# A change to a kernel

A Trainium2 kernel in raw Bass. Each change is traced through the code before it is run; then its result is given, and at the end why.

## The inputs

From the reference program:

~~~python
kernel_name = 'mk_perceiver_d2_seqx_r8_4ee57b'
~~~

The reference program's inputs, by name, type and shape:

~~~text
x: float32 [16, 64, 256]
ctx_512: float32 [16, 128, 64]
L0_xattn_Wq: float32 [2048, 256]
L0_xattn_w_kc_q: float32 [16, 128, 192]
L0_xattn_w_kc_kv: float32 [16, 128, 64]
L0_xattn_W_qr: float32 [16, 192, 64]
L0_xattn_W_kr: float32 [16, 64, 64]
L0_xattn_Wo: float32 [256, 2048]
L0_attn_c_attn_w: float32 [256, 768]
L0_attn_c_attn_b: float32 [768]
L0_attn_c_proj_w: float32 [256, 256]
L0_attn_c_proj_b: float32 [256]
L0_attn_cam_gate: float32 [128]
L0_attn_cam_w0: float32 [1]
L0_attn_cam_w1: float32 [1]
L0_ffn_w_gate: float32 [1024, 256]
L0_ffn_w_up: float32 [1024, 256]
L0_ffn_w_down: float32 [256, 1024]
L0_ffn_ln_weight: float32 [1024]
L1_xattn_Wq: float32 [2048, 256]
L1_xattn_w_kc_q: float32 [16, 128, 192]
L1_xattn_w_kc_kv: float32 [16, 128, 64]
L1_xattn_W_qr: float32 [16, 192, 64]
L1_xattn_W_kr: float32 [16, 64, 64]
L1_xattn_Wo: float32 [256, 2048]
L1_attn_W_Q: float32 [16, 256, 128]
L1_attn_b_Q: float32 [16, 128]
L1_attn_W_K: float32 [16, 256, 128]
L1_attn_b_K: float32 [16, 128]
L1_attn_W_V: float32 [16, 256, 128]
L1_attn_b_V: float32 [16, 128]
L1_attn_W_O: float32 [16, 128, 256]
L1_attn_b_O: float32 [256]
L1_ffn_w_gating: float32 [2, 256, 1024]
L1_ffn_w_linear: float32 [1024, 256]
~~~

## The kernel

This version passes the check below. Parts that the changes do not touch are left out, as marked.

~~~python
from contextlib import ExitStack
import numpy as np
import concourse.bass as bass
from concourse import mybir
ALU = mybir.AluOpType
ACT = mybir.ActivationFunctionType
AX = mybir.AxisListType
F32 = mybir.dt.float32
F16 = mybir.dt.float16
BF16 = mybir.dt.bfloat16
F8 = mybir.dt.float8e4
P = 128
B, S, D = 16, 64, 256
L, DC, DCQ, R, K = 128, 64, 192, 64, 128
H = 16
PAIRS = H // 2
TILES = B * S // P
# ... lines 18 to 20 left out
FFN = 1024
# ... lines 22 to 24 left out
QUANT_MAX = 127.0
ROUND = 1.5 * 2.0 ** 23
BIG = 3.0e38
# ... lines 28 to 31 left out
def wait(eng, sem, value):
    if isinstance(value, int) and value <= 0:
        return
    eng.wait_ge(sem, value)
# ... lines 36 to 41 left out
        mm = nc.tensor.matmul(out, lhs, rhs, start=(n == 0), stop=(n == last))
# ... lines 43 to 45 left out
def normalise_steps(nc, g, tag, first_bank=6, store=None):
# ... lines 47 to 51 left out
    TWOS = TILES // 2
    def statistics(dve, q):
        group = range(q * TH, (q + 1) * TH)
        dve.drain()
        for t in group:
            nc.vector.bn_stats(m.all_stats[:, t, :], m.x[:, t, :])
        dve.drain()
        for t in group:
            nc.vector.bn_aggr(m.all_moments[:, t, :], m.all_stats[:, t, :])
        dve.drain()
        rows = slice(q * TH, (q + 1) * TH)
        nc.vector.tensor_scalar(m.all_var[:, rows], m.all_moments[:, rows, 1], LN_EPS, None,
                                ALU.add).then_inc(moments_done, 1)
    def rstd(pool, q):
        pool.wait_ge(moments_done, q + 1)
        rows = slice(q * TH, (q + 1) * TH)
# ... lines 68 to 70 left out
    def scale(dve, q):
        dve.wait_ge(rstd_done, q + 1)
        for t in range(q * TH, (q + 1) * TH):
            nc.vector.tensor_scalar(m.all_xn[:, t, :], m.x[:, t, :], m.all_moments[:, t, 0:1],
                                    m.all_rstd[:, t:t + 1], ALU.subtract, ALU.mult).then_inc(normed, 1)
    def transpose(pe, k):
        pe.wait_ge(normed, 2 * k + 2)
        wait(pe, hi_done if store else lo_done, k - 1)
        for j in range(2):
            for c in range(CC):
                mm = nc.tensor.transpose(turn[k % 2][:, c, j, :], m.all_xn[:, 2 * k + j, c * P:(c + 1) * P],
                                         m.ident[:])
        mm.then_inc(turned, 1)
    def high(act, k):
# ... lines 85 to 87 left out
        else:
            nc.scalar.activation(m.xt_hi[:, :, 2 * k:2 * k + 2, :], turn[k % 2], ACT.Copy).then_inc(hi_done, 1)
# ... lines 90 to 96 left out
    def vector(dve):
        statistics(dve, 0)
        statistics(dve, 1)
        scale(dve, 0)
        scale(dve, 1)
        if not store:
            lows(dve)
    def lows(dve):
        for k in range(TWOS):
            low(dve, k)
    def tensor(pe):
        for k in range(TWOS):
            transpose(pe, k)
    def scalar(act):
        for k in range(TWOS):
            high(act, k)
    ln = Fields()
    ln.statistics, ln.scale, ln.lows = statistics, scale, lows
    ln.gpsimd, ln.vector, ln.tensor, ln.scalar = gpsimd, vector, tensor, scalar
    ln.ready, ln.ready_count = hi_done if store else lo_done, TWOS
    return ln
def rotate_keys_steps(nc, g, own):
# ... lines 119 to 121 left out
    kv_loaded, rotated = g.sem("kv_loaded"), g.sem("kv_rotated")
    kv_turned, kv_hi, kv_lo = g.sem("kv_turned"), g.sem("kv_hi"), g.sem("kv_lo")
# ... lines 124 to 127 left out
    def gpsimd(pool):
# ... lines 129 to 132 left out
        for out, first, table in ((m.kv2[:, :, 0, :], kv[:], cos),
                                  (crossed[:, :, 0:hd], kv[:, :, hd:DC], sin[:, :, 0:hd]),
                                  (crossed[:, :, hd:DC], kv[:, :, 0:hd], sin[:, :, hd:DC])):
            nc.gpsimd.tensor_tensor(out=out, in0=first, in1=table, op=ALU.mult).then_inc(rotated, 1)
        pool.wait_ge(rotated, 3)
        nc.gpsimd.tensor_tensor(out=m.kv2[:, :, 0, :], in0=m.kv2[:, :, 0, :], in1=crossed[:],
# ... lines 139 to 162 stand in the diff
    return keys
def pair_loop(eng, step):
    step(0, 0, 0, True)
    step(1, 1, 0, True)
    with eng.Fori(1, PAIRS // 2 - 1) as i:
        step(2 * i, 0, i, True)
        step(2 * i + 1, 1, i, True)
    step(PAIRS - 2, 0, PAIRS // 2 - 1, True)
    step(PAIRS - 1, 1, PAIRS // 2 - 1, False)
def latent_query_steps(nc, g, tag, done, first_bank, products=1):
# ... lines 173 to 175 left out
    def high(act, n, u, half):
        act.wait_ge(done, products * (2 * n + half + 1))
        src = g.bank[first_bank + half][:].rearrange("p (b s) -> p b s", b=BH)
        for e in range(2):
            nc.scalar.activation(m.q_stack[0:HD, half * BH:(half + 1) * BH, 2 * n + e, :],
                                 src[e * HD:(e + 1) * HD], ACT.Copy).then_inc(hi_done, 1)
    def low(dve, n, u, half):
        dve.wait_ge(hi_done, 2 * (2 * n + half) + 2)
        src = g.bank[first_bank + half][:].rearrange("p (b s) -> p b s", b=BH)
        for e in range(2):
            at = (slice(half * BH, (half + 1) * BH), 2 * n + e)
# ... lines 187 to 191 left out
def prepare_attention_weights(nc, g, own):
    m, a = g.m, g.a
    raw = own.enter_context(nc.sbuf_tensor("raw_attn", [P, CC, 3 * D], F32))
# ... lines 195 to 206 left out
    def split(pool):
        pool.wait_ge(loaded, 16)
        nc.gpsimd.tensor_scalar(m.attn_w_hi[:], raw[:], 1.0, 0.0, ALU.mult, ALU.add).then_inc(stepped, 1)
# ... lines 210 to 218 left out
def ternary_weight_steps(nc, g, own):
# ... lines 220 to 229 left out
    def round_weights(pool):
# ... lines 231 to 238 left out
        after(nc.gpsimd.partition_all_reduce(size_all[:], size[:], P, bass.bass_isa.ReduceOp.add))
        after(nc.gpsimd.tensor_scalar(m.ffn_mean[:], size_all[:], 1.0 / (FFN * D), None, ALU.mult))
        after(nc.gpsimd.tensor_scalar(m.ffn_mean[:], m.ffn_mean[:], QUANT_EPS, None, ALU.max))
        after(nc.gpsimd.tensor_tensor(out=inverse[:], in0=m.ffn_mean[:], in1=minus_one[:], op=ALU.pow))
        for k in range(3):
            raw = m.raw_ffn[:, k, :]
            after(nc.gpsimd.tensor_scalar(raw, raw, inverse[:, k:k + 1], ROUND, ALU.mult, ALU.add))
            after(nc.gpsimd.tensor_scalar(raw, raw, -ROUND, 1.0, ALU.add, ALU.mult))
# ... lines 247 to 251 left out
def cross_project_plain(nc, g):
    m, a = g.m, g.a
    Q2 = DCQ // 2
    with ExitStack() as own:
        def sb(name, shape, dt):
            return own.enter_context(nc.sbuf_tensor(name, shape, dt))
# ... lines 258 to 265 left out
        a_done, a_kept = g.sem("p0_a_done"), g.sem("p0_a_kept")
        b_done, b_kept = g.sem("p0_b_done"), g.sem("p0_b_kept")
        m_done, m_hi, m_lo = g.sem("p0_m_done"), g.sem("p0_m_hi"), g.sem("p0_m_lo")
        o_done, o_kept = g.sem("p0_o_done"), g.sem("p0_o_kept")
        q_done = g.sem("p0_q_done")
        lat = latent_query_steps(nc, g, "p0", q_done, 4)
        bank_a = g.bank[0][0:Q2, 0:4 * DC].rearrange("p (h c d) -> p h c d", h=2, c=2)
        bank_b = g.bank[1][:, 0:2 * DC].rearrange("p (h d) -> p h d", h=2)
# ... lines 274 to 279 stand in the diff
        x_loaded, ident_loaded = g.sem("x_loaded"), g.sem("ident_loaded")
        block = own.enter_context(nc.Block())
        @block.gpsimd
        def _(pool):
            nc.gpsimd.memset(m.minus_half[:], -0.5).then_inc(g.fixed, 1)
            pool.wait_ge(g.fixed, 1)
            ln.gpsimd(pool)
            keys.gpsimd(pool)
            prep.split(pool)
        @block.sync
        def _(sp):
            x_in = a["x"].rearrange("(t p) d -> p t d", p=P)
            for q in range(2):
                rows = slice(q * TH, (q + 1) * TH)
                sp.dma_start(m.x[:, rows, :], x_in[:, rows, :]).then_inc(x_loaded, 16)
            sp.dma_start(m.ident[:], a["ident"]).then_inc(ident_loaded, 16)
            def step(n, u, i, more):
# ... lines 297 to 301 left out
                if isinstance(n, int) and n == 1:
                    keys.sync(sp)
# ... lines 304 to 307 left out
        def _(pe):
            def multiply_a(n, u, i):
                pe.wait_ge(loaded[u], 16 * LOADS * (i + 1))
                wait(pe, a_kept, n)
# ... lines 312 to 316 left out
            def multiply_o(n, u):
                wait(pe, o_kept, n)
# ... lines 319 to 322 left out
            def multiply_b(n, u):
                pe.wait_ge(a_kept, n + 1)
                wait(pe, b_kept, n)
# ... lines 326 to 329 left out
            def multiply_m(n, u):
                pe.wait_ge(b_kept, n + 1)
                wait(pe, m_lo, n)
# ... lines 333 to 338 left out
            def project(n, u, half):
                pe.wait_ge(m_lo, n + 1)
# ... lines 341 to 346 left out
            def step(n, u, i, more):
                v = 1 - u
                if more:
                    multiply_a(n + 1, v, i + u)
                project(n, u, 0)
                if more:
                    multiply_b(n + 1, v)
# ... lines 354 to 359 stand in the diff
            multiply_m(0, 0)
            pe.wait_ge(ident_loaded, 16)
# ... lines 362 to 372 stand in the diff
                act.wait_ge(a_done, n + 1)
                wait(act, b_done, n)
                nc.scalar.activation(fold_a[:], bank_a, ACT.Copy).then_inc(a_kept, 1)
            def keep_o(n):
                act.wait_ge(o_done, n + 1)
                nc.scalar.activation(m.out_mat[:, n, :], bank_o, ACT.Copy).then_inc(o_kept, 1)
            def keep_b(n):
                act.wait_ge(b_done, n + 1)
                wait(act, m_done, n)
                nc.scalar.activation(fold_b[:], bank_b, ACT.Copy).then_inc(b_kept, 1)
            def keep_m(n, u):
                act.wait_ge(m_done, n + 1)
                wait(act, q_done, 2 * (n - 1))
                nc.scalar.activation(fold_hi[u][:], bank_m, ACT.Copy).then_inc(m_hi, 1)
            def step(n, u, i, more):
                v = 1 - u
                if more:
                    keep_a(n + 1)
                lat.high(act, n, u, 0)
                if more:
                    keep_b(n + 1)
# ... lines 394 to 406 stand in the diff
                dve.wait_ge(m_hi, n + 1)
                nc.vector.tensor_tensor(fold_lo[u][:], bank_m, fold_hi[u][:],
                                        ALU.subtract).then_inc(m_lo, 1)
            def step(n, u, i, more):
                lat.low(dve, n, u, 0)
# ... lines 412 to 422 stand in the diff
    with ExitStack() as own:
        def sb(name, shape, dt):
            return own.enter_context(nc.sbuf_tensor(f"{tag}_{name}", shape, dt))
        probs = [sb(f"probs{u}", [P, PAIRS, L], F32) for u in range(2)]
        probs_t = [sb(f"probs_t{u}", [P, PAIRS, P], F32) for u in range(2)]
        keys = [sb(f"keys{u}", [P, DC], F32) for u in range(2)]
        ctx_t = sb("ctx_t", [P, PAIRS, 2, S], F32)
        neg_max = [sb(f"neg_max{u}", [P, PAIRS], F32) for u in range(2)]
        total = [sb(f"total{u}", [P, PAIRS], F32) for u in range(2)]
        inverse = [sb(f"inverse{u}", [P, PAIRS], F32) for u in range(2)]
# ... lines 433 to 446 left out
        def tile_loop(eng, step, after=lambda i: None):
            step(0, True, False, False)
            step(1, True, True, False)
            with eng.Fori(2, TILES) as i:
                step(i, True, True, True)
            after(TILES - 1)
            step(TILES, False, True, True)
            after(TILES)
            step(TILES + 1, False, False, True)
            after(TILES + 1)
        @block.tensor
        def _(pe):
            def step(i, head, middle, tail):
                for u in range(2):
# ... lines 461 to 469 left out
                    if tail:
# ... lines 471 to 473 left out
                        for n in range(u * HP, (u + 1) * HP):
                            mm = nc.tensor.matmul(out_bank, ctx_t[:, n, :, :].rearrange("p b s -> p (b s)"),
                                                  m.out_mat[:, n, :], start=(n == 0), stop=(n == PAIRS - 1))
# ... lines 477 to 487 left out
                    if middle:
# ... lines 489 to 491 left out
                        for e in range(2):
                            mm = nc.tensor.matmul(
                                mix_bank[u][e * DC:(e + 1) * DC, :].rearrange("p (n s) -> p n s", n=PAIRS),
# ... lines 495 to 515 left out
        def _(pool):
            def step(i, head, middle, tail):
                for u in range(2):
                    j = 2 * i + u
                    if head:
                        wait(pool, mixed, j - 1)
                        nc.gpsimd.tensor_copy(keys[u][:], m.kv2[:, j, 0, :]).then_inc(keys_kept, 1)
                    if head:
                        for q in range(2):
                            at = slice(q * HP, (q + 1) * HP)
                            pool.wait_ge(inverted, 2 * j + q + 1)
                            nc.gpsimd.tensor_tensor(
                                out=probs[u][:, at, :], in0=probs[u][:, at, :],
                                in1=inverse[u][:, at].unsqueeze(2).broadcast_to([P, HP, L]),
                                op=ALU.mult).then_inc(normed, 1)
# ... lines 531 to 533 left out
        def _(dve):
# ... lines 535 to 540 left out
            def step(i, head, middle, tail):
                for u in range(2):
# ... lines 543 to 558 left out
                    if tail and u == 1:
                        t = i - 2
                        dve.wait_ge(out_done, t + 1)
                        nc.vector.tensor_tensor(m.x[:, t, :], m.x[:, t, :], out_bank,
                                                ALU.add).then_inc(added, 1)
# ... lines 564 to 580 left out
def self_attention_cam(nc, g):
    m = g.m
    SCALE = 1.0 / float(np.sqrt(D // H))
    with ExitStack() as own:
        def sb(name, shape, dt=F32):
            return own.enter_context(nc.sbuf_tensor(f"sa_{name}", shape, dt))
# ... lines 587 to 628 left out
        def _(pool):
            pool.wait_ge(g.l0_loaded, 16 * L0_LOADS)
            nc.gpsimd.tensor_tensor(out=m.x[:], in0=m.x[:],
                                    in1=m.proj_bias[:].unsqueeze(1).broadcast_to([P, TILES, D]),
                                    op=ALU.add).then_inc(biased, 1)
# ... lines 634 to 697 left out
        def _(act):
            act.wait_ge(weighed, 1)
            nc.scalar.activation(sig[:], layer_weight[:], ACT.Exp, scale=-1.0).then_inc(weighed, 1)
# ... lines 701 to 707 left out
            def keep_turned(w, t, used):
                act.wait_ge(turned[w], t + 1)
                wait(act, used, t)
                nc.scalar.activation(probs_t[w][:], turn_bank[w], ACT.Copy).then_inc(turn_kept[w], 1)
            def step(i, u, head, tail, ahead):
# ... lines 713 to 721 left out
                if head:
                    act.wait_ge(cam_done, i + 1)
                    wait(act, scored[1], i - 1)
                    nc.scalar.activation(cam[u][:], cam_bank, ACT.Tanh,
                                         scale=m.cam_gate[:]).then_inc(cam_tanh, 1)
                    if isinstance(i, int) and i == 0:
                        prep.size_of(act, 2)
                if tail:
                    act.wait_ge(mixed, t + 1)
                    wait(act, out_done, t)
                    nc.scalar.activation(ctx_t[:], mix_bank, ACT.Copy).then_inc(mix_kept, 1)
            tile_loop(act, step)
        @block.vector
        def _(dve):
            dve.wait_ge(g.l0_loaded, 16 * L0_LOADS)
            nc.vector.scalar_tensor_tensor(layer_weight[:], m.cam_w1[:], 0.5, m.cam_w0[:],
                                           ALU.mult, ALU.add).then_inc(weighed, 1)
            dve.wait_ge(weighed, 2)
            nc.vector.tensor_scalar(sig[:], sig[:], 1.0, None, ALU.add).then_inc(weighed, 1)
# ... lines 741 to 743 left out
            def softmax_max(w, t):
# ... lines 745 to 748 left out
                nc.vector.tensor_tensor_reduce(
                    out=masked[w][:], in0=score_bank[w], in1=m.mask[:], scale=-SCALE, scalar=BIG,
                    op0=ALU.add, op1=ALU.min, accum_out=neg_max[w][:]).then_inc(maxed[w], 1)
            def softmax_norm(w, t):
# ... lines 753 to 755 left out
                nc.vector.tensor_scalar(probs[w][:], probs[w][:], inverse[w][:], None,
                                        ALU.mult).then_inc(normed[w], 1)
            def keep_qk(i, u):
                dve.wait_ge(qk_done, i + 1)
                wait(dve, scored[1], i - 1)
                nc.vector.tensor_tensor(qk[u][:], qk_bank, m.qk_bias[:].unsqueeze(2).broadcast_to([P, 4, P]),
                                        ALU.add).then_inc(qk_kept, 1)
            def keep_v(i, u):
                dve.wait_ge(v_done, i + 1)
                wait(dve, mixed, i - 1)
                nc.vector.tensor_tensor(v[u][:], v_bank, m.v_bias[:], ALU.add).then_inc(v_kept, 1)
            def step(i, u, head, tail, ahead):
# ... lines 768 to 781 left out
                if head:
                    dve.wait_ge(cam_tanh, i + 1)
                    nc.vector.tensor_scalar(cam[u][:], cam[u][:], layer_weight[:], None,
                                            ALU.mult).then_inc(cam_kept, 1)
                if tail:
                    dve.wait_ge(out_done, t + 1)
                    dve.wait_ge(biased, 1)
                    nc.vector.tensor_tensor(m.x[:, t, :], m.x[:, t, :], out_bank,
                                            ALU.add).then_inc(added, 1)
            keep_qk(0, 0)
            keep_v(0, 0)
            tile_loop(dve, step)
def ternary_ffn(nc, g):
    m = g.m
    FT, TWOS = FFN // P, TILES // 2
# ... lines 797 to 812 stand in the diff
        x_largest, x_ready, x_turned = g.sem("tf_x_largest"), g.sem("tf_x_ready"), g.sem("tf_x_turned")
        x_kept = g.sem("tf_x_kept")
# ... lines 815 to 820 stand in the diff
        gate_bank, up_bank = [g.bank[0][:], g.bank[1][:]], [g.bank[2][:], g.bank[3][:]]
        x_bank = g.bank[4][:].bitcast(BF16).rearrange("p (c t n) -> p c t n", c=CC, t=TH)
        h_bank = g.bank[5][:].bitcast(BF16).rearrange("p (c n) -> p c n", c=FT)
        down_bank = [g.bank[6][:, 0:D], g.bank[7][:, 0:D]]
        block = own.enter_context(nc.Block())
        @block.sync
        def _(sp):
            for u in range(2):
# ... lines 829 to 839 stand in the diff
                nc.gpsimd.tensor_tensor(out=rms[:, rows], in0=mean_sq[:, rows],
                                        in1=m.minus_half[:].broadcast_to([P, 2]),
                                        op=ALU.pow).then_inc(rms_done, 1)
        @block.tensor
        def _(pe):
# ... lines 845 to 852 left out
            def gate_up(t):
                for q in range(2):
                    cols = slice(q * 512, (q + 1) * 512)
# ... lines 856 to 861 left out
            def down(t):
                pe.wait_ge(h_ready, t // 2 + 1)
                wait(pe, h_kept, t)
                for c in range(FT):
                    mm = nc.tensor.transpose(h_bank[:, c, :], h_int[t // 2 % 2][:, t % 2, c * P:(c + 1) * P],
# ... lines 867 to 881 left out
            for t in range(TILES - 4, TILES):
                down(t)
        @block.scalar
        def _(act):
            def keep_x(q):
                act.wait_ge(x_turned, q + 1)
                nc.scalar.activation(x_t[:, :, q * TH:(q + 1) * TH, :], x_bank, ACT.Copy).then_inc(x_kept, 1)
            def silu(t):
                for q in range(2):
                    act.wait_ge(gated, 2 * t + q + 1)
                    wait(act, multiplied, 2 * (t - 2) + q + 1)
                    nc.scalar.activation(gate[t % 2][:, q, :], gate_bank[q], ACT.Silu,
                                         scale=gate_scale[:, t:t + 1]).then_inc(silued, 1)
            def keep_h(t):
                act.wait_ge(h_turned, t + 1)
                wait(act, down_done, t - 1)
                nc.scalar.activation(h_t[t % 2][:], h_bank, ACT.Copy).then_inc(h_kept, 1)
# ... lines 899 to 906 stand in the diff
                silu(t)
                if t >= 4 and t % 2:
# ... lines 909 to 916 stand in the diff
                rows = slice(q * TH, (q + 1) * TH)
                nc.vector.tensor_reduce(largest[:, rows], m.all_xn[:, rows, :], AX.X, ALU.max,
                                        apply_absolute_value=True)
                dve.drain()
                nc.vector.tensor_scalar(largest[:, rows], largest[:, rows], QUANT_EPS, None, ALU.max)
                dve.drain()
                nc.vector.reciprocal(x_inv[:, rows], largest[:, rows])
                nc.vector.tensor_scalar(x_scale[:, rows], largest[:, rows], 1.0 / QUANT_MAX, None, ALU.mult)
                dve.drain()
                nc.vector.tensor_scalar(x_inv[:, rows], x_inv[:, rows], QUANT_MAX, None, ALU.mult)
                nc.vector.tensor_scalar(gate_scale[:, rows], x_scale[:, rows], m.ffn_mean[:, 0:1], None, ALU.mult)
                nc.vector.tensor_scalar(up_scale[:, rows], x_scale[:, rows], m.ffn_mean[:, 1:2], None, ALU.mult)
                dve.drain()
                for t in range(q * TH, (q + 1) * TH):
                    nc.vector.tensor_scalar(rounded[:, t, :], m.all_xn[:, t, :], x_inv[:, t:t + 1], ROUND,
                                            ALU.mult, ALU.add)
                dve.drain()
                nc.vector.tensor_scalar(x_int[:, rows, :], rounded[:, rows, :], ROUND, QUANT_MAX,
                                        ALU.subtract, ALU.min).then_inc(x_ready, 1)
            def multiply(t):
# ... lines 937 to 944 stand in the diff
                dve.wait_ge(squared, 2 * k + 2)
                nc.vector.tensor_tensor(mean_sq[:, rows], squares[:, rows], up_scale[:, rows], ALU.mult)
                dve.drain()
                nc.vector.tensor_tensor(mean_sq[:, rows], mean_sq[:, rows], up_scale[:, rows], ALU.mult)
# ... lines 949 to 958 stand in the diff
                nc.vector.tensor_tensor(h_max[:, rows], h_max[:, rows], factor[:, rows], ALU.mult)
                dve.drain()
                nc.vector.tensor_scalar(h_max[:, rows], h_max[:, rows], QUANT_EPS, None, ALU.max)
                dve.drain()
                nc.vector.reciprocal(h_inv[:, rows], h_max[:, rows])
                nc.vector.tensor_scalar(down_scale[:, rows], h_max[:, rows], m.ffn_mean[:, 2:3], 1.0 / QUANT_MAX,
                                        ALU.mult, ALU.mult)
# ... lines 966 to 979 stand in the diff
                nc.vector.scalar_tensor_tensor(m.x[:, t, :], down_bank[t % 2], down_scale[:, t:t + 1],
                                               m.x[:, t, :], ALU.mult, ALU.add).then_inc(added, 1)
            ln.statistics(dve, 0)
            ln.statistics(dve, 1)
            ln.scale(dve, 0)
            dve.drain()
            round_rows(0)
            ln.scale(dve, 1)
            dve.drain()
            round_rows(1)
# ... lines 990 to 1004 stand in the diff
    m = g.m
    for dst, name in ((m.wq, "l1_wq"), (m.wkcq1, "l1_wkcq"), (m.wqr1, "l1_wqr"), (m.wkr, "l1_wkr"),
                      (m.wkv, "l1_wkv"), (m.wo, "l1_wo")):
        eng.dma_start(dst[u][:], g.a[name][n]).then_inc(g.r1_loaded[u], 16)
def cross_project_rotary(nc, g):
    m, a = g.m, g.a
    NCH = 2 * DCQ // P
    with ExitStack() as own:
        def sb(name, shape, dt=F32):
            return own.enter_context(nc.sbuf_tensor(f"r1_{name}", shape, dt))
# ... lines 1015 to 1026 left out
        a_done, a_hi, a_kept = g.sem("r1_a_done"), g.sem("r1_a_hi"), g.sem("r1_a_kept")
        o_done, o_kept = g.sem("r1_o_done"), g.sem("r1_o_kept")
        big_done, rotated, big_used = g.sem("r1_big_done"), g.sem("r1_rotated"), g.sem("r1_big_used")
# ... lines 1030 to 1054 left out
        def _(sp):
            sp.dma_start(qcos[:], a["qcos"]).then_inc(tables, 16)
            sp.dma_start(qsin[:], a["qsin"]).then_inc(tables, 16)
            def step(n, u, i, more):
                if isinstance(n, int) and n < 2:
# ... lines 1060 to 1066 left out
        def _(pe):
# ... lines 1068 to 1076 left out
            def multiply_a(n, u):
                wait(pe, a_kept, n)
# ... lines 1079 to 1086 left out
            def multiply_o(n, u):
                wait(pe, o_kept, n)
# ... lines 1089 to 1092 left out
            def big(n, u, k):
                half, c = k // NCH, k % NCH
                wait(pe, rotated, STEPS * n + k - 1)
# ... lines 1096 to 1114 left out
            def step(n, u, i, more):
                v = 1 - u
                pe.wait_ge(g_lo, n + 1)
                pe.wait_ge(a_kept, n + 1)
# ... lines 1119 to 1139 left out
        def _(act):
            def keep_g(n, u):
                act.wait_ge(g_done, n + 1)
                wait(act, big_done, 2 * NCH * (n - 1))
                for c in range(CC):
                    nc.scalar.activation(big_hi[u][:, c, :], g_bank[c], ACT.Copy).then_inc(g_hi, 1)
# ... lines 1146 to 1154 left out
            def keep_o(n):
                act.wait_ge(o_done, n + 1)
                nc.scalar.activation(m.out_mat[:, n, :], o_bank, ACT.Copy).then_inc(o_kept, 1)
            def high(n, k):
                act.wait_ge(rotated, STEPS * n + k + 1)
                wait(act, big_used, STEPS * n + k - 2)
                nc.scalar.activation(turned_hi[k % NCH][:], turned_q[k % NCH][:],
                                     ACT.Copy).then_inc(turned_high, 1)
# ... lines 1163 to 1183 left out
        def _(dve):
# ... lines 1185 to 1190 left out
            def keep_a(n, u):
# ... lines 1192 to 1196 left out
                ins.then_inc(a_kept, 1)
            def rotate(n, k):
# ... lines 1199 to 1205 left out
                ins.then_inc(rotated, 1)
# ... lines 1207 to 1238 left out
def self_attention_rotary(nc, g):
    m, a = g.m, g.a
    SCALE = 1.0 / float(np.sqrt(P))
    HD = P // 2
    with ExitStack() as own:
        def sb(name, shape, dt=F32):
            return own.enter_context(nc.sbuf_tensor(f"ra_{name}", shape, dt))
        raw, bias, v_bias, wo = m.ra_raw, m.ra_bias, m.ra_v_bias, m.ra_wo
# ... lines 1247 to 1294 left out
        def _(sp):
            def load(h, v):
# ... lines 1297 to 1301 left out
                if not isinstance(h, int) or 3 <= h <= H:
                    sp.wait_ge(bias_loaded[w], 16)
                    sp.wait_ge(crossing, 4 * (h - 2))
                    sp.dma_start(bias[w][:], a["l1_attn_b"][h - 1]).then_inc(bias_loaded[w], 16)
# ... lines 1306 to 1323 left out
        def _(pool):
# ... lines 1325 to 1330 left out
            nc.gpsimd.tensor_tensor(out=m.x[:], in0=m.x[:],
                                    in1=out_bias[:].unsqueeze(1).broadcast_to([P, TILES, D]),
                                    op=ALU.add).then_inc(biased, 1)
            def step(n, f, i):
                project, score, mix, out = stages(n)
                e = f % 2
                if project:
                    for k in range(2):
                        pool.wait_ge(crossing, 2 * n + k + 1)
                        nc.gpsimd.tensor_tensor(out=direct[e][k][:], in0=direct[e][k][:],
                                                in1=crossed[k][:], op=ALU.add).then_inc(roped, 1)
                if score:
                    pool.wait_ge(inverted, n)
                    nc.gpsimd.tensor_tensor(out=probs[1 - e][:], in0=probs[1 - e][:],
                                            in1=inverse[1 - e][:].unsqueeze(2).broadcast_to([P, TH, P]),
                                            op=ALU.mult).then_inc(normed, 1)
# ... lines 1347 to 1356 left out
        def _(pe):
# ... lines 1358 to 1364 left out
            def step(n, f, i):
# ... lines 1366 to 1387 left out
                if out:
                    pe.wait_ge(mix_kept, n - 2)
                    pe.wait_ge(wo_low, 1 if isinstance(n, int) and n < 4 else 4)
# ... lines 1391 to 1420 left out
        def _(act):
            def split_high(h, v, trips):
                act.wait_ge(loaded[v], 16 * trips)
                wait(act, v_done, 2 * (h - 1))
                nc.scalar.activation(w_hi[v][:], raw[v][:], ACT.Copy).then_inc(w_high, 1)
            def step(n, f, i):
# ... lines 1427 to 1431 left out
                if mix:
                    act.wait_ge(turned, n - 1)
                    wait(act, mixed, n - 2)
                    nc.scalar.activation(probs_t[:], turn_bank, ACT.Copy).then_inc(turn_kept, 1)
                if score:
                    act.wait_ge(maxed, n)
                    wait(act, turned, n - 2)
                    for t in range(TH):
                        ins = nc.scalar.activation(probs[1 - e][:, t, :], masked[1 - e][:, t, :], ACT.Exp,
                                                   bias=neg_max[1 - e][:, t:t + 1], scale=-1.0,
                                                   accum_out=total[1 - e][:, t:t + 1])
                    ins.then_inc(exped, 1)
                if project:
                    act.wait_ge(v_done, n + 1)
                    wait(act, mixed, n - 3)
                    nc.scalar.activation(v_sb[f][:], v_bank, ACT.Copy).then_inc(v_kept, 1)
                if mix:
# ... lines 1449 to 1452 left out
                    nc.scalar.activation(z_hi[e][:], mix_bank.rearrange("p (t n) -> p t n", t=TH),
                                         ACT.Identity, bias=v_bias[v][:]).then_inc(z_high, 1)
                if isinstance(n, int) and n < 4:
                    act.wait_ge(g.ra_wo_loaded, 16)
                    heads = slice(n * HQ, (n + 1) * HQ)
                    nc.scalar.activation(wo_hi[:, heads, :], wo[:, heads, :], ACT.Copy).then_inc(wo_high, 1)
# ... lines 1459 to 1461 left out
        def _(dve):
# ... lines 1463 to 1477 left out
            def step(n, f, i):
# ... lines 1479 to 1482 left out
                if score:
                    for t in range(TH):
# ... lines 1485 to 1489 left out
                        ins = nc.vector.tensor_tensor_reduce(
                            out=masked[1 - e][:, t, :], in0=score_bank[:, t, :], in1=mask[:],
                            scale=-SCALE, scalar=BIG, op0=ALU.add, op1=ALU.min,
# ... lines 1493 to 1496 left out
                if out:
                    u = 1 - e
                    for q in range(2):
# ... lines 1500 to 1503 left out
                        nc.vector.tensor_tensor(m.x[:, at, :], m.x[:, at, :], out_bank[q],
                                                ALU.add).then_inc(added, 1)
# ... lines 1506 to 1509 left out
                if mix:
                    dve.wait_ge(z_high, n - 1)
                    nc.vector.scalar_tensor_tensor(z_lo[e][:], mix_bank.rearrange("p (t n) -> p t n", t=TH),
                                                   v_bias[((f + 2) % 4) // 2][:], z_hi[e][:],
                                                   ALU.add, ALU.subtract).then_inc(mix_kept, 1)
            dve.wait_ge(tables, 64)
            unit_loop(dve, step)
def gated_ffn_fp8(nc, g):
    m, a = g.m, g.a
    FT = FFN // P
    with ExitStack() as own:
        def sb(name, shape, dt=F32):
            return own.enter_context(nc.sbuf_tensor(f"gf_{name}", shape, dt))
        w8 = [sb("gate_w8", [P, CC, FFN], F8), sb("up_w8", [P, CC, FFN], F8), sb("down_w8", [P, FT, D], F8)]
        x8 = sb("x8", [P, CC, TILES, P], F8)
        gate = [sb(f"gate{q}", [P, 512], BF16) for q in range(2)]
# ... lines 1526 to 1550 left out
        def _(sp):
# ... lines 1552 to 1557 left out
            sp.wait_ge(stored, 16 * TILES)
# ... lines 1559 to 1591 left out
        def _(act):
            def step(i, u):
                v = 1 - u
                if has(i, 0):
                    for q in range(2):
                        act.wait_ge(upped, 2 * i + q + 1)
                        wait(act, multiplied, 2 * (i - 2) + q + 1)
                        nc.scalar.activation(up[u][:, q, :], up_bank[q], ACT.Copy).then_inc(up_kept, 1)
# ... lines 1600 to 1602 left out
                if has(i, 3):
                    act.wait_ge(down_done, i - 2)
                    wait(act, added, i - 4)
                    nc.scalar.activation(down[v][:], down_bank, ACT.Copy).then_inc(down_kept, 1)
# ... lines 1607 to 1613 left out
        def _(dve):
            def step(i, u):
# ... lines 1616 to 1621 left out
                if has(i, 0):
                    for q in range(2):
                        dve.wait_ge(gated, 2 * i + q + 1)
                        wait(dve, gelued, 2 * (i - 1) + q + 1)
                        nc.vector.tensor_copy(gate[q][:], gate_bank[q]).then_inc(gate_kept, 1)
                if has(i, 1):
                    for q in range(2):
# ... lines 1629 to 1631 left out
                        nc.vector.tensor_tensor(h[v][:, q, :], gate_act[v][:, q, :], up[v][:, q, :],
                                                ALU.mult).then_inc(multiplied, 1)
                if has(i, 4):
                    dve.wait_ge(down_kept, i - 3)
                    nc.vector.tensor_tensor(m.x[:, i - 4, :], m.x[:, i - 4, :], down[u][:],
                                            ALU.add).then_inc(added, 1)
# ... lines 1638 to 1647 left out
def build_program(nc, a, phases=99):
    with ExitStack() as ctx:
        def sb(name, shape, dt=F32):
            return ctx.enter_context(nc.sbuf_tensor(name, shape, dt))
        bank = [ctx.enter_context(nc.psum_tensor(f"bank{k}", [P, 512], F32)) for k in range(8)]
# ... lines 1653 to 1662 left out
        m.all_xn = sb("all_xn", [P, TILES, D])
# ... lines 1664 to 1670 left out
        g.m, g.a, g.bank = m, a, bank
        layer_sems = []
        def sem(name):
            layer_sems.append(nc.alloc_semaphore(name=name))
            return layer_sems[-1]
        g.sem = sem
        g.fixed = g.sem("fixed")
# ... lines 1678 to 1711 left out
        m.ra_bias, m.ra_v_bias = ([sb(f"ra_{n}{v}", [P, w]) for v in range(2)] for n, w in (("bias", 2), ("v_bias", 1)))
# ... lines 1713 to 1727 left out
def shape_tables():
# ... lines 1729 to 1746 left out
    row = np.arange(P)
# ... lines 1748 to 1758 left out
def laid_out(inputs):
# ... lines 1760 to 1774 left out
    bias = np.asarray(inputs["L0_attn_c_attn_b"])
# ... lines 1776 to 1817 left out
~~~

## The check

Each version is built for the chip and then run in the instruction-level simulator with its race detector on. The run must end, and the outputs must be finite and agree with the reference within bounds. A version can fail by a data race, a semaphore race, a deadlock, NaN or inf, wrong values, a read of memory that it has not written, or a refusal by the build. The simulator fills memory that was never written with NaN and refuses most reads of bytes that still belong to an earlier tile.

## Change 1, to the kernel above

~~~diff
--- before.py
+++ after.py
@@ -139,24 +139,25 @@
                                 op=ALU.add).then_inc(rotated, 1)
         pool.wait_ge(rotated, 4)
         nc.gpsimd.tensor_scalar(m.kv2[:, :, 1, :], m.kv2[:, :, 0, :], 1.0, None, ALU.mult).then_inc(rotated, 1)
-    def tensor(pe):
-        pe.wait_ge(rotated, 5)
-        for q in range(4):
+    bank = [g.bank[k][:] for k in (6, 7)]
+    def tensor(pe, groups):
+        for q in groups:
+            pe.wait_ge(rotated, 5)
+            wait(pe, kv_lo, q - 1)
             for b in range(4 * q, 4 * q + 4):
-                mm = nc.tensor.transpose(g.bank[q][:, (b % 4) * P:(b % 4 + 1) * P],
+                mm = nc.tensor.transpose(bank[q % 2][:, (b % 4) * P:(b % 4 + 1) * P],
                                          m.kv2[:, b, :, :].rearrange("p a d -> p (a d)"), m.ident[:])
             mm.then_inc(kv_turned, 1)
-    def scalar(act):
-        for q in range(4):
+    def scalar(act, groups):
+        for q in groups:
             act.wait_ge(kv_turned, q + 1)
             nc.scalar.activation(m.kvt_hi[:, 4 * q:4 * q + 4, :],
-                                 g.bank[q][:].rearrange("p (b l) -> p b l", b=4),
-                                 ACT.Copy).then_inc(kv_hi, 1)
-    def vector(dve):
-        for q in range(4):
+                                 bank[q % 2].rearrange("p (b l) -> p b l", b=4), ACT.Copy).then_inc(kv_hi, 1)
+    def vector(dve, groups):
+        for q in groups:
             dve.wait_ge(kv_hi, q + 1)
             nc.vector.tensor_tensor(m.kvt_lo[:, 4 * q:4 * q + 4, :],
-                                    g.bank[q][:].rearrange("p (b l) -> p b l", b=4),
+                                    bank[q % 2].rearrange("p (b l) -> p b l", b=4),
                                     m.kvt_hi[:, 4 * q:4 * q + 4, :], ALU.subtract).then_inc(kv_lo, 1)
     keys = Fields()
     keys.sync, keys.gpsimd, keys.tensor, keys.scalar, keys.vector = sync, gpsimd, tensor, scalar, vector
@@ -274,6 +275,7 @@
         bank_m = g.bank[2][:, 0:CC * P].rearrange("p (c n) -> p c n", c=CC)
         bank_o = g.bank[3][:, 0:D]
         LOADS = 6
+        KEY_GROUPS = {1: (0, 1), PAIRS - 2: (2, 3)}
         prep = prepare_attention_weights(nc, g, own)
         keys = rotate_keys_steps(nc, g, own)
         ln = normalise_steps(nc, g, "ln0")
@@ -354,6 +356,8 @@
                     multiply_o(n + 1, v)
                     multiply_m(n + 1, v)
                 project(n, u, 1)
+                if isinstance(n, int) and n in KEY_GROUPS:
+                    keys.tensor(pe, KEY_GROUPS[n])
             multiply_a(0, 0, 0)
             multiply_o(0, 0)
             multiply_b(0, 0)
@@ -362,11 +366,6 @@
             ln.tensor(pe)
             pe.wait_ge(ln.ready, ln.ready_count)
             pair_loop(pe, step)
-            pe.wait_ge(a_kept, PAIRS)
-            pe.wait_ge(b_kept, PAIRS)
-            pe.wait_ge(m_lo, PAIRS)
-            pe.wait_ge(o_kept, PAIRS)
-            keys.tensor(pe)
         @block.scalar
         def _(act):
             def keep_a(n):
@@ -394,13 +393,14 @@
                     keep_o(n + 1)
                     keep_m(n + 1, v)
                 lat.high(act, n, u, 1)
+                if isinstance(n, int) and n in KEY_GROUPS:
+                    keys.scalar(act, KEY_GROUPS[n])
             keep_a(0)
             keep_o(0)
             keep_b(0)
             keep_m(0, 0)
             ln.scalar(act)
             pair_loop(act, step)
-            keys.scalar(act)
         @block.vector
         def _(dve):
             def keep_m(n, u):
@@ -412,11 +412,12 @@
                 if more:
                     keep_m(n + 1, 1 - u)
                 lat.low(dve, n, u, 1)
+                if isinstance(n, int) and n in KEY_GROUPS:
+                    keys.vector(dve, KEY_GROUPS[n])
             dve.wait_ge(x_loaded, 32)
             ln.vector(dve)
             keep_m(0, 0)
             pair_loop(dve, step)
-            keys.vector(dve)
 def cross_attention(nc, g, tag, load_ahead=None):
     m = g.m
     HP = PAIRS // 2
@@ -797,16 +798,17 @@
     with ExitStack() as own:
         def sb(name, shape, dt=F32):
             return own.enter_context(nc.sbuf_tensor(f"tf_{name}", shape, dt))
-        rounded = sb("rounded", [P, TILES, D])
+        rounded = m.all_xn
         x_int = sb("x_int", [P, TILES, D], BF16)
         x_t = sb("x_t", [P, CC, TILES, P], BF16)
         largest, x_inv, x_scale = sb("largest", [P, TILES]), sb("x_inv", [P, TILES]), sb("x_scale", [P, TILES])
         gate_scale, up_scale = sb("gate_scale", [P, TILES]), sb("up_scale", [P, TILES])
         gate = [sb(f"gate{u}", [P, 2, 512]) for u in range(2)]
-        h = [sb(f"h{u}", [P, 2, FFN]) for u in range(2)]
+        h = [sb(f"h{u}", [P, 2, FFN]) for u in range(3)]
         square = sb("square", [P, FFN])
         squares, mean_sq, rms = sb("squares", [P, TILES]), sb("mean_sq", [P, TILES]), sb("rms", [P, TILES])
         factor, h_max, h_inv = sb("factor", [P, TILES]), sb("h_max", [P, TILES]), sb("h_inv", [P, TILES])
+        rounding = sb("rounding", [P, 1])
         h_scale, down_scale = sb("h_scale", [P, TILES]), sb("down_scale", [P, TILES])
         h_int = [sb(f"h_int{u}", [P, 2, FFN], BF16) for u in range(2)]
         h_t = [sb(f"h_t{u}", [P, FT, P], BF16) for u in range(2)]
@@ -815,6 +817,7 @@
         gated, upped, silued = g.sem("tf_gated"), g.sem("tf_upped"), g.sem("tf_silued")
         multiplied, squared, mean_done = g.sem("tf_multiplied"), g.sem("tf_squared"), g.sem("tf_mean")
         rms_done, weighted = g.sem("tf_rms"), g.sem("tf_weighted")
+        h_scaled, shifted, fixed = g.sem("tf_h_scaled"), g.sem("tf_shifted"), g.sem("tf_fixed")
         h_ready, h_turned, h_kept = g.sem("tf_h_ready"), g.sem("tf_h_turned"), g.sem("tf_h_kept")
         down_done, added = g.sem("tf_down"), g.sem("tf_added")
         ln = normalise_steps(nc, g, "tf_ln")
@@ -829,11 +832,12 @@
                 load_rotary_pair(nc, g, sp, u, u)
         @block.gpsimd
         def _(pool):
+            nc.gpsimd.memset(rounding[:], ROUND).then_inc(fixed, 1)
             ln.gpsimd(pool)
             for k in range(TWOS):
                 for t in (2 * k, 2 * k + 1):
                     pool.wait_ge(squared, t + 1)
-                    nc.gpsimd.tensor_tensor(out=h[k % 2][:, t % 2, :], in0=h[k % 2][:, t % 2, :],
+                    nc.gpsimd.tensor_tensor(out=h[k % 3][:, t % 2, :], in0=h[k % 3][:, t % 2, :],
                                             in1=m.ln_weight[:], op=ALU.mult).then_inc(weighted, 1)
                 rows = slice(2 * k, 2 * k + 2)
                 pool.wait_ge(mean_done, k + 1)
@@ -899,8 +903,15 @@
             def sum_squares(t):
                 act.wait_ge(multiplied, 2 * t + 2)
                 wait(act, squared, t)
-                nc.scalar.activation(square[:], h[t // 2 % 2][:, t % 2, :], ACT.Square,
+                nc.scalar.activation(square[:], h[t // 2 % 3][:, t % 2, :], ACT.Square,
                                      accum_out=squares[:, t:t + 1]).then_inc(squared, 1)
+            def shift(k):
+                act.wait_ge(h_scaled, k + 1)
+                for e in range(2):
+                    row = h[k % 3][:, e, :]
+                    nc.scalar.activation(row, row, ACT.Identity, bias=rounding[:],
+                                         scale=h_scale[:, 2 * k + e:2 * k + e + 1]).then_inc(shifted, 1)
+            act.wait_ge(fixed, 1)
             for t in range(TILES):
                 if t % TH == 0:
                     keep_x(t // TH)
@@ -909,8 +920,13 @@
                     keep_h(t - 5)
                     keep_h(t - 4)
                 sum_squares(t)
-            for t in range(TILES - 4, TILES):
-                keep_h(t)
+                if t >= 2 and t % 2:
+                    shift(t // 2 - 1)
+            keep_h(TILES - 4)
+            keep_h(TILES - 3)
+            shift(TWOS - 1)
+            keep_h(TILES - 2)
+            keep_h(TILES - 1)
         @block.vector
         def _(dve):
             def round_rows(q):
@@ -937,8 +953,8 @@
                 for q in range(2):
                     dve.wait_ge(silued, 2 * t + q + 1)
                     dve.wait_ge(upped, 2 * t + q + 1)
-                    wait(dve, h_ready, t // 2 - 1)
-                    nc.vector.tensor_tensor(h[t // 2 % 2][:, t % 2, q * 512:(q + 1) * 512], gate[t % 2][:, q, :],
+                    wait(dve, h_ready, t // 2 - 2)
+                    nc.vector.tensor_tensor(h[t // 2 % 3][:, t % 2, q * 512:(q + 1) * 512], gate[t % 2][:, q, :],
                                             up_bank[q], ALU.mult).then_inc(multiplied, 1)
             def mean_squares(k):
                 rows = slice(2 * k, 2 * k + 2)
@@ -949,10 +965,10 @@
                 dve.drain()
                 nc.vector.tensor_scalar(mean_sq[:, rows], mean_sq[:, rows], 1.0 / FFN, RMS_EPS,
                                         ALU.mult, ALU.add).then_inc(mean_done, 1)
-            def round_h(k):
-                rows, u = slice(2 * k, 2 * k + 2), k % 2
+            def scale_h(k):
+                rows = slice(2 * k, 2 * k + 2)
                 dve.wait_ge(weighted, 2 * k + 2)
-                nc.vector.tensor_reduce(h_max[:, rows], h[u][:], AX.X, ALU.max, apply_absolute_value=True)
+                nc.vector.tensor_reduce(h_max[:, rows], h[k % 3][:], AX.X, ALU.max, apply_absolute_value=True)
                 dve.wait_ge(rms_done, k + 1)
                 nc.vector.tensor_tensor(factor[:, rows], rms[:, rows], up_scale[:, rows], ALU.mult)
                 dve.drain()
@@ -966,14 +982,13 @@
                 dve.drain()
                 nc.vector.tensor_tensor(h_inv[:, rows], h_inv[:, rows], factor[:, rows], ALU.mult)
                 dve.drain()
-                nc.vector.tensor_scalar(h_scale[:, rows], h_inv[:, rows], QUANT_MAX, None, ALU.mult)
-                dve.drain()
-                for e in range(2):
-                    nc.vector.tensor_scalar(h[u][:, e, :], h[u][:, e, :], h_scale[:, 2 * k + e:2 * k + e + 1],
-                                            ROUND, ALU.mult, ALU.add)
-                dve.drain()
+                nc.vector.tensor_scalar(h_scale[:, rows], h_inv[:, rows], QUANT_MAX, None,
+                                        ALU.mult).then_inc(h_scaled, 1)
+            def store_h(k):
+                u = k % 2
+                dve.wait_ge(shifted, 2 * k + 2)
                 wait(dve, h_turned, 2 * (k - 1))
-                nc.vector.tensor_scalar(h_int[u][:], h[u][:], ROUND, QUANT_MAX,
+                nc.vector.tensor_scalar(h_int[u][:], h[k % 3][:], ROUND, QUANT_MAX,
                                         ALU.subtract, ALU.min).then_inc(h_ready, 1)
             def add(t):
                 dve.wait_ge(down_done, t + 1)
@@ -990,15 +1005,19 @@
             for k in range(TWOS):
                 for t in (2 * k, 2 * k + 1):
                     multiply(t)
+                    if t == 2 * k and k >= 2:
+                        store_h(k - 2)
                     if t == 2 * k and k >= 1:
                         mean_squares(k - 1)
                 if k >= 1:
-                    round_h(k - 1)
+                    scale_h(k - 1)
                 if k >= 2:
                     add(2 * k - 4)
                     add(2 * k - 3)
+            store_h(TWOS - 2)
             mean_squares(TWOS - 1)
-            round_h(TWOS - 1)
+            scale_h(TWOS - 1)
+            store_h(TWOS - 1)
             for t in range(TILES - 4, TILES):
                 add(t)
 def load_rotary_pair(nc, g, eng, n, u):
~~~

### Trace

1. The hunks in diff order.
- `rotate_keys_steps`: transposes move from banks 0 to 3 to a ring of banks 6 and 7. `tensor`, `scalar` and `vector` take `groups`, and PE gains `wait(pe, kv_lo, q - 1)`.
- `cross_project_plain`: `KEY_GROUPS = {1: (0, 1), PAIRS - 2: (2, 3)}`. Key work moves into `step` on PE, ACT and DVE, and four PE waits after the loop go.
- `ternary_ffn` buffers: `rounded` becomes `m.all_xn`, `h` has three slots, `rounding` [P, 1] is new, and semaphores `h_scaled`, `shifted`, `fixed` are new.
- Pool: memset of `rounding`, and `h[k % 3]`.
- ACT: `h[t // 2 % 3]`, new `shift(k)`, reordered tail of `keep_h`.
- DVE: `multiply` waits `h_ready` at `t // 2 - 2`; `round_h` splits into `scale_h` and `store_h`.

2. Are banks 6 and 7 free when key group 0 is written? The pair banks are 0 to 3 (`bank_a`, `bank_b`, `bank_m`, `bank_o`), and `latent_query_steps(..., 4)` uses 4 and 5. `normalise_steps(nc, g, "ln0")` defaults to `first_bank=6`, so its turn buffers sit there. PE runs `pe.wait_ge(ln.ready, ln.ready_count)` before `pair_loop`; with no store, that is `lo_done >= 4`, raised after the last split of those banks. Free.

3. Ring by hand. PAIRS is 8, so keys run at int n = 1 and n = 6; the Fori covers n = 2 to 5 with a symbolic n, which `isinstance` excludes. Each group runs once.
- q=0: `rotated >= 5`, no kv_lo wait, bank 6.
- q=1: value 0 is skipped, bank 7.
- q=2: kv_lo >= 1, bank 6. q=3: kv_lo >= 2, bank 7.

kv_lo reaching q-1 means DVE finished group q-2, and DVE had waited `kv_hi >= q + 1` for each group, so ACT's read ended too. The Trainium skill's PSUM page makes even an ACT read against a DVE read of one bank an error; here kv_hi orders them. Four transposes of 128 fp32 columns fill one 2 KiB bank exactly.

4. Can the new position deadlock? At n=1 PE issues the pair-2 products and `project(1, 1)`, then the keys; ACT ends `lat.high(act, n, u, 1)`, then the keys; DVE ends `lat.low(dve, n, u, 1)`, then the keys. The three agree. `rotated` needs Pool, which needs the kv load that SP issues at n == 1. SP lines 297 to 301 are left out, but nothing printed makes SP's step 1 depend on PE's keys. At n=6 the kv_lo values were already produced at n=1. No cycle appears.

5. The removed PE waits on `a_kept`, `b_kept`, `m_lo` and `o_kept` protected banks 0 to 3 from the key transposes. Those transposes no longer touch those banks, and the waits inside `multiply_*` remain. Their purpose has gone.

6. `rounded = m.all_xn`: is a value destroyed before its last reader? `round_rows(q)` first reduces `m.all_xn[:, rows, :]`, then drains several times, then writes `rounded[:, t, :]` from the same addresses. The overlap is exact, not shifted, so the split-port hazard of a partial overlap on the VectorE page does not arise. A drain precedes the read into `x_int`. `ln.scale(dve, 1)` writes rows 4 to 7 only, and round_rows(1) reads only those. No other printed reader in this layer uses normalised rows afterwards. Dtype is F32 on both sides.

7. Space: removing `rounded` frees 8*256*4 = 8192 bytes; the third h adds 2*1024*4 = 8192. `rounding` adds 4 bytes plus any padding. Growth is negligible.

8. `rounding`: Pool's memset increments `fixed`, and ACT runs `act.wait_ge(fixed, 1)` before its loop. `h_scale` is written by `scale_h` with `.then_inc(h_scaled, 1)`, and `shift` waits `k + 1`. Both are [P, 1] fp32 pointer operands, which the ScalarE page allows for bias and scale. ROUND is exact in fp32. ACT's affine rounds once where DVE rounded twice, so only near-ties could differ by one quantum.

9. Is in-place `shift(k)` ordered against other users of h[k % 3]? `sum_squares` precedes Pool through `squared`; Pool's weighting precedes DVE through `weighted >= 2k + 2`; DVE's reduce is followed by drains before the instruction that raises h_scaled. ACT then writes, and `store_h` waits `shifted >= 2k + 2`, both rows. Every link is a semaphore or a drain.

10. Slot reuse: multiply for group k writes slot k % 3, last held by group k-3. `wait(dve, h_ready, t // 2 - 2)` requires k-2 increments, meaning store_h(k-3) is done. For k=3: h_ready >= 1, so store_h(0) is done, slot 0. For k=2 the value is 0 and slot 2 is fresh. Correct.
h_int: `wait(dve, h_turned, 2 * (k - 1))` covers both transposes of group k-2.

11. Do ACT, DVE and PE wait on each other for ever?
- ACT t=3: shift(0) needs h_scaled 1. DVE, k=1: multiply 2, mean_squares(0), multiply 3, scale_h(0). Multiply 3 needs only silu(3), already issued.
- DVE k=2: multiply 4, store_h(0) (shifted 2 from t=3), mean_squares(1) (squared 4), multiply 5, scale_h(1), add 0 and 1.
- ACT t=5: silu(5), keep_h(0), keep_h(1), sum_squares(5), shift(1). keep_h(0) needs PE's down(0), which needs h_ready 1, raised before multiply 5. The adds need down_done, which comes through those keep_h calls. shift(1) needs scale_h(1), before the adds.
- k=3: multiply 6 needs h_ready 1; store_h(1) needs shifted 4 from t=5. At t=7, keep_h(2) and keep_h(3) need h_ready 2, already raised; shift(2) needs scale_h(2), which follows multiply 7.

PE lines 867 to 881 are left out. The printed ACT order keeps keep_h(0) after silu(5), so the place of down(0) relative to gate_up(5) is constrained as before; h_ready 1 now comes later, but still needs nothing beyond multiply 4 and shift(0).

12. Tail: DVE does store_h(2) (shifted 6), mean_squares(3), scale_h(3), store_h(3), adds 4 to 7. ACT does keep_h(4) and keep_h(5) (h_ready 3), shift(3), keep_h(6) and keep_h(7). The h_scaled 4 that shift(3) needs waits on squared and weighted 8 and rms_done 4, none behind keep_h. store_h(3) needs h_turned 4, long past. down(4) and down(5) can need only adds of earlier tiles, 2 and 3, which precede store_h(2). It drains.

13. Neighbours on DVE: the drain that followed h_scale is gone, but no later DVE instruction reads h_scale. `down_scale`, read by `add`, is followed by the drain before the h_inv multiply. The reduce writes h_max, then `factor` is written, and a drain precedes use of both.

14. Weighing: no fault found. The riskiest new access is ACT's in-place write of h[k % 3] between DVE's reduce and DVE's store, closed by `act.wait_ge(h_scaled, k + 1)` and `dve.wait_ge(shifted, 2 * k + 2)`. Residual doubt lies in the unseen PE order of the feed-forward layer. The forecast is a pass.

Verdict before the run: it passes the check (chance of passing: 88 in 100).

### Result

The version passed the check.

## Why change 1 passed

A near version deadlocked:

~~~text
DeadlockException: Deadlock detected!
simulate(): machine quiescent with 48 timeline(s) still parked — deadlock:
  core 0 I-2605: parked on SemWait { wait: SyncWait { sync_type: semaphore, id: 200, ant_name: Some("tf_mean"), wait_mode: sem_ge_imm, wait_value: Some(2), wait_reg: None }, receive_overhead_ns: 35 }
  core 0 I-2701: parked on SemWait { wait: SyncWait { sync_type: semaphore, id: 198, ant_name: Some("tf_multiplied"), wait_mode: sem_ge_imm, wait_value: Some(9), wait_reg: None }, receive_overhead_ns: 29 }
[cut]
~~~

From that version to this one (the hunks that bear on the fault; 5 others are left out):

~~~diff
--- before.py
+++ after.py
@@ -805,5 +805,5 @@
         gate_scale, up_scale = sb("gate_scale", [P, TILES]), sb("up_scale", [P, TILES])
         gate = [sb(f"gate{u}", [P, 2, 512]) for u in range(2)]
-        h = [sb(f"h{u}", [P, 2, FFN]) for u in range(2)]
+        h = [sb(f"h{u}", [P, 2, FFN]) for u in range(3)]
         square = sb("square", [P, FFN])
         squares, mean_sq, rms = sb("squares", [P, TILES]), sb("mean_sq", [P, TILES]), sb("rms", [P, TILES])
@@ -954,6 +954,6 @@
                     dve.wait_ge(silued, 2 * t + q + 1)
                     dve.wait_ge(upped, 2 * t + q + 1)
-                    wait(dve, h_ready, t // 2 - 1)
-                    nc.vector.tensor_tensor(h[t // 2 % 2][:, t % 2, q * 512:(q + 1) * 512], gate[t % 2][:, q, :],
+                    wait(dve, h_ready, t // 2 - 2)
+                    nc.vector.tensor_tensor(h[t // 2 % 3][:, t % 2, q * 512:(q + 1) * 512], gate[t % 2][:, q, :],
                                             up_bank[q], ALU.mult).then_inc(multiplied, 1)
             def mean_squares(k):
~~~

The tightest place is DVE program order in `ternary_ffn`. `store_h(k - 2)` stands after `multiply(2 * k)`, so that multiply must not wait for the store that follows it. At k = 2 the code asks `wait(dve, h_ready, t // 2 - 2)`, which is 0 and is skipped. At k = 3, t = 6, it asks for 1, raised by `store_h(0)` right after `multiply(4)`. Three slots, `h[t // 2 % 3]`, make the looser count safe: group 3 reuses slot 0, whose last reader is `store_h(0)`.

The near version had two slots and `t // 2 - 1`. Its `multiply(4)` waited for h_ready 1, but only `store_h(0)`, behind it on the same engine, could raise that. DVE then stops with multiplied at 8, four tiles of two halves, and `mean_squares(1)` is never reached. The message fits: a wait for `tf_multiplied` 9 is parked, and so is a wait for `tf_mean` 2, which is Pool's `mean_done` wait at k = 1. The printed part of the message does not show the h_ready wait, so that link is read from the code. The deciding rule also comes from the code: a wait cannot be met by an increment queued behind it on the same engine.

On a chip. No chip run of this version is shown, and a pass in the simulator leaves that open.

The trace in hindsight. The forecast was right. Steps 10 and 11 decided it: the h_ready count was run for k = 2 and k = 3, and `store_h(0)` was placed after multiply 4.

Step 11 is false in "Multiply 3 needs only silu(3)": `multiply` also has `dve.wait_ge(upped, 2 * t + q + 1)`, which is 7 and 8 for t = 3, raised outside the printed lines.

Step 4 rested on left-out SP lines, and steps 11 and 12 on left-out PE lines. The pass settles, in the simulator, the doubt about PE's order and the in-place write of `shift`.

To carry over. When a change moves a buffer's releasing step behind the next writer on the same engine, recount the writer's wait for each trip: the increment it asks for must already stand earlier in that queue, and the slot count must allow that looser wait.
